# A change to a kernel

A Trainium2 kernel in Tile. Each change is traced through the code before it is run; then its result is given, and at the end why.

## The inputs

The reference program's inputs, by name, type and shape:

~~~text
x: float32 [16, 384, 16, 16]
L0_conv_qk_w: float32 [768, 384]
L0_conv_alpha: float32 [1, 12, 1, 1]
L0_conv_beta: float32 [1, 12, 1, 1]
L0_conv_gamma: float32 [1, 12, 1, 1]
L1_conv_dw_w: float32 [384, 1, 7, 7]
L1_conv_dw_b: float32 [384]
L1_conv_ln_g: float32 [384]
L1_conv_ln_b: float32 [384]
L1_conv_w1: float32 [384, 1536]
L1_conv_b1: float32 [1536]
L1_conv_grn_g: float32 [1536]
L1_conv_grn_b: float32 [1536]
L1_conv_w2: float32 [1536, 384]
L1_conv_b2: float32 [384]
L2_conv_fusion_w: float32 [384, 768]
L2_conv_fusion_b: float32 [384]
L2_conv_ln_w: float32 [384]
L2_conv_ln_b: float32 [384]
L3_conv_bn1_w: float32 [384]
L3_conv_bn1_b: float32 [384]
L3_conv_bn1_m: float32 [384]
L3_conv_bn1_v: float32 [384]
L3_conv_cw1: float32 [384, 384]
L3_conv_cb1: float32 [384]
L3_conv_dw: float32 [384, 1, 3, 3]
L3_conv_db: float32 [384]
L3_conv_bn2_w: float32 [384]
L3_conv_bn2_b: float32 [384]
L3_conv_bn2_m: float32 [384]
L3_conv_bn2_v: float32 [384]
L3_conv_cw2: float32 [384, 384]
L3_conv_cb2: float32 [384]
L3_conv_qkv_w: float32 [1152, 384]
L3_conv_proj_w: float32 [384, 384]
L3_conv_proj_b: float32 [384]
L3_conv_ln_w: float32 [384]
L3_conv_ln_b: float32 [384]
L3_conv_mlp_w1: float32 [384, 1536]
L3_conv_mlp_b1: float32 [1536]
L3_conv_mlp_w2: float32 [1536, 384]
L3_conv_mlp_b2: float32 [384]
~~~

## The kernel

This version passes the check below. Parts that the changes do not touch are left out, as marked.

~~~python
from contextlib import ExitStack
import concourse.bass as bass
import concourse.tile as tile
from concourse import mybir
from concourse.bass import ts
from concourse.masks import make_identity
from concourse._compat import with_exitstack
F32 = mybir.dt.float32
AF = mybir.ActivationFunctionType
ALU = mybir.AluOpType
AX = mybir.AxisListType
PSUM = bass.MemoryType.PSUM
P = 128
C = 384
NC = C // P
NB = 2
NF = 8
HW = 16
S = HW * HW
N = NF * S
HD = 32
NPAIR = C // (2 * HD)
FF = 4 * C
NFC = FF // P
BLK = 512
NBLK = N // BLK
NIP = NBLK
NQC = N // P
ADDS = ((4, 4, 4, 4), (4, 4, 4, 4))
XB, YB, SB = 12, 2, 22
TB = BLK // P
RB = 2 * HW
HD3 = 48
MOST = 1e18
NJ = 4
PJ = 2 * HD3
NZ = PJ + 2
_VECS = [
    ("alpha", 1), ("beta", 1), ("gamma", 1),
    ("L1_dw_w", 49), ("L1_dw_b", 1), ("L1_ln_g", 1), ("L1_ln_b", 1), ("L1_b2", 1),
    ("L2_fusion_b", 1), ("L2_ln_w", 1), ("L2_ln_b", 1),
    ("L3_bn1_w", 1), ("L3_bn1_b", 1), ("L3_bn1_m", 1), ("L3_bn1_v", 1), ("L3_cb1", 1),
# ... lines 43 to 46 left out
_WIDE = ["L1_b1", "L1_grn_g", "L1_grn_b", "L3_mlp_b1"]
_COL, _NCOL = {}, 0
# ... lines 49 to 54 left out
class InOrder:
    def __init__(self, tc, engine):
        self.tc, self.engine, self.last = tc, engine, None
    def __getattr__(self, name):
        make = getattr(self.engine, name)
        def pinned(*args, **kw):
            self.last = self.tc.keep_in_program_order(make(*args, **kw))
            return self.last
        return pinned
class Op:
    def __init__(self, engine, length, after=(), takes=(), gives=(), makes=None, lag=0.15, table=None):
        self.engine, self.length, self.after, self.lag = engine, length, after, lag
        self.takes, self.gives, self.makes, self.table = takes, gives, makes, table
        self.ready = None
class Plan:
    def __init__(self, room):
        self.room = {tag: [0.0] * n for tag, n in room.items()}
        self.free_at = {e: 0.0 for e in ("PE", "ACT", "DVE", "SP")}
        self.made, self.table = {}, None
    def start(self, op):
        at = self.free_at.get(op.engine, 0.0)
        for a in op.after:
            a = a if isinstance(a, Op) else self.made.get(a)
            if a is None or a.ready is None:
                return None
            at = max(at, a.ready)
        for tag, n in op.takes:
            free = self.room[tag]
            if len(free) < n:
                return None
            at = max(at, free[n - 1])
        if op.table and op.table != self.table:
            at += 1.3
        return at
    def run(self, op):
        at = self.start(op)
        assert at is not None
        for tag, n in op.takes:
            del self.room[tag][:n]
        if op.engine:
            self.free_at[op.engine] = at + op.length
        op.ready = at + op.length + op.lag
        for tag, n in op.gives:
            self.room[tag] = sorted(self.room[tag] + [op.ready] * n)
        if op.makes:
            self.made[op.makes] = op
        self.table = op.table or self.table
    def level(self):
        at = max(self.free_at.values())
        self.free_at = {e: at for e in self.free_at}
    def step(self, task):
        if task.head is None or self.start(task.head) is None:
            return False
        self.run(task.head)
        task.advance()
        return True
    def all(self, tasks, slack):
        while True:
            starts = []
            for t in tasks:
                at = None if t.head is None else self.start(t.head)
                if at is not None:
                    starts.append((at, t.rank, t))
            if not starts:
                assert all(t.head is None for t in tasks), [t.name for t in tasks if t.head]
                return
            first = min(starts, key=lambda s: s[:2])[0] + slack
            self.step(min((s for s in starts if s[0] <= first), key=lambda s: (s[1], s[0]))[2])
class Task:
    def __init__(self, name, rank, ops):
        self.name, self.rank, self.ops = name, rank, ops
        self.head = next(ops, None)
    def advance(self):
        self.head = next(self.ops, None)
def channel_means(dve, pool, X, cols, b):
    parts = pool.tile([P, NC, NBLK], F32, tag="parts", name=f"parts_{b}")
    gm = pool.tile([P, NC], F32, tag="gm", name=f"gm_{b}")
    def part(n):
        dve.tensor_reduce(parts[:, :, n], X[b][n], AX.X, ALU.add)
    def whole():
        dve.tensor_reduce(gm, parts, AX.X, ALU.add)
        dve.scalar_tensor_tensor(gm, gm, -1.0 / N, cols("gamma"), ALU.mult, ALU.mult)
    return gm, [*(lambda n=n: part(n) for n in range(NBLK)), whole]
def attention_general(tc, X, L0, block, col, cols, ident, first_loads):
    nc = tc.nc
    with ExitStack() as actx:
        wqp = actx.enter_context(tc.tile_pool(name="wqp", bufs=1))
        wqk_sb = wqp.tile([P, NC, 2, C], F32, name="wqk_sb")
        first_loads(wqk_sb)
        vp = actx.enter_context(tc.tile_pool(name="vp", bufs=NQC))
        qkp = actx.enter_context(tc.tile_pool(name="qkp", bufs=2))
        ep = actx.enter_context(tc.tile_pool(name="ep", bufs=2))
        np_ = actx.enter_context(tc.tile_pool(name="np", bufs=4))
        sp = actx.enter_context(tc.tile_pool(name="sp", bufs=2))
        ps1 = actx.enter_context(tc.tile_pool(name="ps1", bufs=2, space=PSUM))
        ps2 = actx.enter_context(tc.tile_pool(name="ps2", bufs=2, space=PSUM))
        psa = actx.enter_context(tc.tile_pool(name="psa", bufs=2, space=PSUM))
        def bank(name):
            return ps1.tile([P, BLK], F32, tag="bank", name=name)
        for b in range(NB):
            V = []
            for t in range(NQC):
                pt = bank(f"vt_{b}_{t}")
                for c in range(NC):
                    nc.tensor.transpose(
                        pt[:, ts(c, P)], X[b][t // TB][:, c, ts(t % TB, P)], ident
                    )
                v = vp.tile([P, NPAIR, 3, HD], F32, tag="v", name=f"v_{b}_{t}")
# ... lines 163 to 173 left out
            for pr in range(NPAIR):
                g, half = pr // 2, pr % 2
                q = qkp.tile([P, N], F32, tag="q", name=f"q_{b}_{pr}")
                k = qkp.tile([P, N], F32, tag="k", name=f"k_{b}_{pr}")
# ... lines 178 to 201 left out
                mx = sp.tile([P, 2 * NQC, NBLK], F32, tag="mx", name=f"mx_{b}_{pr}")
# ... lines 203 to 213 left out
                nm = sp.tile([P, 2 * NQC], F32, tag="nm", name=f"nm_{b}_{pr}")
# ... lines 215 to 217 left out
                nmT = sp.tile([2 * NQC, P], F32, tag="nmT", name=f"nmT_{b}_{pr}")
# ... lines 219 to 226 left out
                for n in range(NBLK):
                    av = psa.tile([P, BLK], F32, tag="av", name=f"av_{b}_{pr}_{n}")
                    for t in range(NQC):
                        st = ps2.tile([P, 2, BLK], F32, tag="st", name=f"st_{b}_{pr}_{n}_{t}")
# ... lines 231 to 239 left out
                        e = ep.tile([P, 2, BLK], F32, tag="e", name=f"e_{b}_{pr}_{n}_{t}")
                        nc.scalar.activation(e, st, AF.Exp)
                        for j in range(2):
                            nc.tensor.matmul(
# ... lines 244 to 246 left out
                                start=(t == 0),
                                stop=(t == NQC - 1),
                            )
                    if half == 0:
                        va[n] = np_.tile([P, BLK], F32, tag="va", name=f"va_{b}_{g}_{n}")
                        dn[n] = np_.tile([P, BLK], F32, tag="dn", name=f"dn_{b}_{g}_{n}")
                    for j in range(2):
                        at = slice(64 * half + HD * j, 64 * half + HD * (j + 1))
                        nc.scalar.copy(va[n][at, :], av[96 * j : 96 * j + HD, :])
                        nc.scalar.copy(dn[n][at, :], av[HD * (j + 1) : HD * (j + 2), :])
                    if half == 1:
                        xg = np_.tile([P, BLK], F32, tag="xg", name=f"xg_{b}_{g}_{n}", bufs=1)
                        nc.scalar.activation(
                            xg,
                            X[b][n][:, g, :],
                            AF.Identity,
                            scale=col("alpha", g),
                            bias=gm[:, g : g + 1],
                        )
                        nc.vector.reciprocal(dn[n], dn[n])
                        nc.vector.tensor_tensor(va[n], va[n], dn[n], ALU.mult)
                        nc.vector.scalar_tensor_tensor(
                            L0[b][n][:, g, :], va[n], col("beta", g), xg, ALU.mult, ALU.add
                        )
def attention(tc, X, L0, block, small, col, cols, ident, ones, load_qk, banks, fill, bound):
    nc = tc.nc
    pe, act, dve = (InOrder(tc, e) for e in (nc.tensor, nc.scalar, nc.vector))
    units = [(b, g) for b in range(NB) for g in range(NC)]
    with ExitStack() as actx:
        pool = lambda name, bufs, **kw: actx.enter_context(tc.tile_pool(name=name, bufs=bufs, **kw))
        wqk_sb = pool("wqp", 1).tile([P, NC, 2, C], F32, name="wqk_sb")
# ... lines 278 to 283 left out
        def bank2(name):
            return pst.tile([P, 2, BLK], F32, tag="st", name=name)
        banks.append(lambda name: bank2(name)[:, 0, :])
        fill(-1)
        def projections(b, g):
            made = {w: [None] * NBLK for w in "qkv"}
            u = b * NC + g
            def qk(j, n):
                w = "qk"[j]
                pp = bank2(f"p{w}_{u}_{n}")
                for c in range(NC):
                    pe.matmul(
                        pp[:, 0, :],
                        wqk_sb[:, c, j, ts(g, P)],
                        X[b][n][:, c, :],
                        start=(c == 0),
                        stop=(c == NC - 1),
                    )
                o = made[w][n] = small(f"{w}_{u}_{n}")
                (act.copy if j == 0 else dve.tensor_copy)(o, pp[:, 0, :])
            def values(n):
                pp = bank2(f"pv_{u}_{n}")
                for t in range(TB):
                    pe.transpose(pp[:, 0, ts(t, P)], X[b][n][:, g, ts(t, P)], ident)
                o = made["v"][n] = small(f"v_{u}_{n}")
                act.copy(o, pp[:, 0, :])
            step = lambda f, *a: lambda: f(*a)
            early = [step(qk, 1, 0), step(qk, 0, 0), step(values, 0)]
            for n in range(1, NBLK):
                early += [step(qk, 1, n), step(values, n)]
            late = [step(qk, 0, n) for n in range(1, NBLK)]
            return made, early, late
        due = {}
        def unit(u, made, gm):
            b, g = units[u]
            q, keys, v = made["q"], made["k"], made["v"]
            adds = ADDS[b]
            acc, sums, rs = {}, {}, {}
            def scores(n, t):
                es = []
                for i in range(2):
                    es.append(ep.tile([P, 2, BLK], F32, tag="e", name=f"e_{u}_{n}_{t}_{i}"))
                sts = [bank2(f"st_{u}_{n}_{t}_{i}") for i in range(2)]
                for h in range(4):
                    rows = slice(HD * h, HD * (h + 1))
                    pe.matmul(
                        sts[h // 2][:, h % 2, :],
                        keys[t // TB][rows, ts(t % TB, P)],
                        q[n][rows, :],
                        start=True,
                        stop=True,
                    )
                for i in range(2):
                    act.activation(es[i], sts[i], AF.Exp, scale=HD**-0.5)
                return es
            def weighted(n, t, es):
                if t == 0:
                    acc["av"] = pacc.tile([P, BLK], F32, tag="av", name=f"av_{u}_{n}")
                for h in range(4):
                    pe.matmul(
                        acc["av"][HD * h : HD * (h + 1), :],
                        v[t // TB][:, (t % TB) * P + HD * h : (t % TB) * P + HD * (h + 1)],
                        es[h // 2][:, h % 2, :],
                        start=(t == 0),
                        stop=(t == NQC - 1),
                    )
                at = t % adds[n]
                for i in range(2):
                    if at == 0:
                        sums[i] = es[i]
                    elif at == 1:
                        s = sp.tile([P, 2, BLK], F32, tag="s", name=f"s_{u}_{n}_{t}_{i}")
                        dve.tensor_tensor(s, sums[i], es[i], ALU.add)
                        sums[i] = s
                    else:
                        dve.tensor_tensor(sums[i], sums[i], es[i], ALU.add)
                k = (u * NBLK + n) * NQC + t
                if at == adds[n] - 1:
                    parts = 1 if t == NQC - 1 else adds[n]
                    for i in range(parts):
                        due.setdefault(k + 2 + i, []).append(
                            lambda i=i, summed=dict(sums): weights(
                                n, t, summed, ts(i, BLK // parts)
                            )
                        )
                for f in due.pop(k, ()):
                    f()
                if t == NQC - 1:
                    va = op.tile([P, BLK], F32, tag="va", name=f"va_{u}_{n}")
                    act.activation(va, acc["av"], AF.Copy, scale=1.0)
                    xg = op.tile([P, BLK], F32, tag="xg", name=f"xg_{u}_{n}")
                    act.activation(
                        xg, X[b][n][:, g, :], AF.Identity, scale=col("alpha", g), bias=gm
                    )
                    due[k + 2].append(lambda: finish(n, va, xg))
                    due.setdefault(k + 5, []).append(lambda: reciprocals(n))
            def weights(n, t, summed, at):
                if t == adds[n] - 1 and at.start == 0:
                    acc["dn"] = pacc.tile([P, BLK], F32, tag="dn", name=f"dn_{u}_{n}")
                for h in range(4):
                    pe.matmul(
                        acc["dn"][HD * h : HD * (h + 1), at],
                        ones[:, :HD],
                        summed[h // 2][:, h % 2, at],
                        start=(t == adds[n] - 1 and at.start == 0),
                        stop=(t == NQC - 1),
                    )
            def finish(n, va, xg):
                if g == 0:
                    L0[b][n] = block(f"l0_{b}_{n}")
                k = u * NBLK + n
                r = op.tile([P, BLK], F32, tag="r", name=f"r_{u}_{n}")
                act.activation(r, acc["dn"], AF.Identity, accum_out=bound[:, 0, k : k + 1])
                dve.reciprocal(r, r)
                rs[n] = r
                dve.tensor_tensor(va, va, r, ALU.mult)
                dve.scalar_tensor_tensor(
                    L0[b][n][:, g, :], va, col("beta", g), xg, ALU.mult, ALU.add
                )
            def reciprocals(n):
                k = u * NBLK + n
                junk = op.tile([P, BLK], F32, tag="junk", name=f"junk_{u}_{n}", bufs=1)
                act.activation(junk, rs.pop(n), AF.Identity, accum_out=bound[:, 1, k : k + 1])
            return scores, weighted
        means = [channel_means(dve, op, X, cols, b) for b in range(NB)]
        for b, (_, steps) in enumerate(means):
            for i, s in enumerate(steps):
                due[b * NC * NBLK * NQC - 36 * b + 3 * i] = [s]
        made, early, late_steps = projections(*units[0])
        for s in early:
            s()
        before = None
        for u, (b, g) in enumerate(units):
            steps = late_steps
            scores, weighted = unit(u, made, means[b][0][:, g : g + 1])
            if u + 1 < len(units):
                made, early, late_steps = projections(*units[u + 1])
                steps = steps + early
            for n in range(NBLK):
                for t in range(NQC):
                    es = scores(n, t)
                    if before:
                        before()
                    before = lambda f=weighted, a=(n, t, es): f(*a)
                    if t % 4 == 0 and steps:
                        steps.pop(0)()
                    fill((u * NBLK + n) * NQC + t)
            assert not steps
        before()
        for k in sorted(due):
            for f in due[k]:
                f()
        banks.pop()
@with_exitstack
def conv_seq_kernel(
    ctx: ExitStack,
    tc: tile.TileContext,
    x: bass.AP,
    wqk: bass.AP,
    vecs: bass.AP,
    w1: bass.AP,
    w2: bass.AP,
    fusion_wT: bass.AP,
# ... lines 447 to 455 left out
):
    nc = tc.nc
    fast = unsafe is not None
    const = ctx.enter_context(tc.tile_pool(name="const", bufs=1))
    blocks = ctx.enter_context(tc.tile_pool(name="blocks", bufs=XB))
    def block(name, tag="x"):
        return blocks.tile([P, NC, BLK], F32, tag=tag, name=name, bufs=XB if tag == "x" else YB)
    X = {b: [block(f"x_{b}_{n}") for n in range(NBLK)] for b in range(NB)}
    vec = const.tile([P, _NCOL], F32, name="vec")
    mk = const.tile([P, NZ + PJ], F32, name="mk")
    def load_x(b, n):
        nc.sync.dma_start(X[b][n], x[:, b, ts(n, BLK)].rearrange("(c p) n -> p c n", p=P))
    def load_qk(t, groups=range(NC)):
        for g in groups:
            for j in range(2):
                nc.sync.dma_start(
                    t[:, :, j, ts(g, P)], wqk[:, j, ts(g, P)].rearrange("(c p) o -> p c o", p=P)
                )
    def first_loads(t):
        load_qk(t, [0])
        for n in range(NBLK):
            load_x(0, n)
        load_qk(t, range(1, NC))
        nc.sync.dma_start(mk, masks)
        for n in range(NBLK):
            load_x(1, n)
    nc.scalar.dma_start(vec, vecs)
    ident = const.tile([P, P], F32, name="ident")
    make_identity(nc, ident)
    ones = const.tile([P, P], F32, name="ones")
    nc.vector.memset(ones, 1.0)
    def col(name, c, k=0):
        at, n = _COL[name]
        return vec[:, at + c * n + k : at + c * n + k + 1]
    def cols(name, n=NC):
        at, _ = _COL[name]
        return vec[:, at : at + n]
    def constant(value, name):
        t = const.tile([P, 1], F32, name=name)
        nc.vector.memset(t, value)
        return t
# ... lines 497 to 499 left out
    for k, bias in (("L3_bn1_", None), ("L3_bn2_", "L3_db")):
        sc = const.tile([P, NC], F32, name=f"sc_{k}")
        sh = const.tile([P, NC], F32, name=f"sh_{k}")
# ... lines 503 to 512 left out
    (sc1, sh1), (sc2, sh2) = bn
    dw3 = const.tile([P, NC, 9], F32, name="dw3")
# ... lines 515 to 520 left out
    fb = const.tile([P, NC], F32, name="fb")
    cb1 = const.tile([P, NC], F32, name="cb1")
    bound = const.tile([P, 2, NB * NC * NBLK], F32, name="bound")
# ... lines 524 to 526 left out
    def open_pool(name, bufs, **kw):
        pools[name] = ctx.enter_context(tc.tile_pool(name=name, bufs=bufs, **kw))
    def small(name):
        return pools["s"].tile([P, BLK], F32, tag="s", name=name)
    def mm(name):
        return banks[-1](name)
    def load(pool, name, src, shape, pn=P):
        t = pools[pool].tile([P, *shape], F32, tag=pool, name=name)
        nc.sync.dma_start(t[:pn], src.rearrange("(k p) o -> p k o", p=pn))
        return t
    def vector(n, **kw):
        return Op("DVE", 0.1 + 0.00104 * n, **kw)
    def scalar(n, **kw):
        return Op("ACT", 0.3 + 0.0007 * n, **kw)
    def tensor(n, **kw):
        return Op("PE", 0.00168 * n, **kw)
    plan = Plan({"s": SB, "mm": 8, "x": XB - 2 * NBLK, "y": YB, "wa": NC, "wb": NC})
    L0 = {b: [None] * NBLK for b in range(NB)}
    Y, W = {}, {}
    FG = FF // NC
    NG = FG // P
    def weights(pool, w, k, first):
        yield Op("SP", 2.5, takes=[(pool, 1)], makes=(pool, first, k), lag=0.0 if pool == "wa" and first + k == 0 else 3.0)
        W[pool, first, k] = (
            load(pool, f"{pool}_{first}_{k}", w[:, ts(k, FG)], (NC, FG))
            if pool == "wa"
            else load(pool, f"{pool}_{first}_{k}", w[ts(k, FG), :], (NG, C))
        )
# ... lines 555 to 568 left out
    def fusion_bias():
        yield tensor(NC, takes=[("mm", 1)])
        pm = mm("pm")
        pe.matmul(pm[:, :NC], ones, cols("L2_fusion_b"), start=True, stop=True)
        fm = pools["tiny"].tile([P, 1], F32, tag="fm1", name="fm1")
        yield vector(NC, gives=[("mm", 1)])
        dve.tensor_reduce(fm, pm[:, :NC], AX.X, ALU.add)
        yield vector(NC)
        dve.scalar_tensor_tensor(
            fb, fm.to_broadcast([P, NC]), -1.0 / C, cols("L2_fusion_b"), ALU.mult, ALU.add
        )
    def prepare():
        for k in range(2):
            fw = pools["tiny"].tile([P, NC], F32, tag="fm", name=f"fm_{k}")
            yield vector(NC * C, after=[("fw", k)])
            dve.tensor_reduce(fw, W["fw"][k], AX.X, ALU.add)
            yield vector(NC)
            dve.tensor_scalar(fw, fw, 1.0 / C, None, ALU.mult)
            yield vector(NC * C, makes=("fw ready", k))
            dve.tensor_tensor(
                W["fw"][k], W["fw"][k], fw.unsqueeze(2).to_broadcast([P, NC, C]), ALU.subtract
# ... lines 590 to 601 left out
        yield vector(NC, gives=[("mm", 1)])
        dve.tensor_tensor(cb1, pb[:, :NC], cols("L3_cb1"), ALU.add)
        yield vector(NC * C, makes="ca ready")
        dve.tensor_tensor(
            W["ca"], W["ca"], sc1.unsqueeze(2).to_broadcast([P, NC, C]), ALU.mult
        )
    def safety():
        yield vector(2 * NB * NC * NBLK)
        top = pools["tiny"].tile([P, 1], F32, tag="top", name="top")
        dve.tensor_reduce(top, bound, AX.XY, ALU.max)
        yield tensor(P, takes=[("mm", 1)])
        pt = mm("pt")
        pe.transpose(pt[:1, :P], top, ident)
        yield vector(P, gives=[("mm", 1)])
        flag = pools["tiny"].tile([1, 1], F32, tag="flag", name="flag")
# ... lines 617 to 620 left out
        dve.tensor_copy(unsafe, flag)
    def depthwise(y, src, weight, bias, taps, last, **kw):
        r = taps // 2
        s3, y3 = (t.rearrange("p (h w) -> p h w", w=RB) for t in (src, y))
        init = scalar(BLK, **kw)
        yield init
        act.activation(y, src, AF.Identity, scale=weight(r * taps + r), bias=bias)
        for dy in range(-r, r + 1):
            h0, h1 = max(0, -dy), HW - max(0, dy)
            for dx in range(-r, r + 1):
                if dy == 0 and dx == 0:
                    continue
                c0, c1 = max(0, -dx) * 2, (HW - max(0, dx)) * 2
                o = y3[:, h0:h1, c0:c1]
                end = dy == r and dx == r
                yield vector((h1 - h0) * (c1 - c0), after=[init], makes=last if end else None)
                dve.scalar_tensor_tensor(
                    o,
                    s3[:, h0 + dy : h1 + dy, c0 + 2 * dx : c1 + 2 * dx],
                    weight((dy + r) * taps + dx + r),
                    o,
                    ALU.mult,
                    ALU.add,
                )
    def convolutions():
        todo = [(0, 0, 0), (0, 1, 0), (0, 0, 1), (0, 0, 2), (0, 1, 1), (0, 1, 2)]
        todo += [(b, i, c) for b in range(NB) for i in range(NBLK) for c in range(NC)][YB * NC :]
        for b, i, c in todo:
            if c == 0:
                tag = "y" if b == 0 or i < YB else "x"
                after = [] if tag == "y" else [("x4", 0, NBLK - 1)]
                yield Op(None, 0.0, after=after, takes=[(tag, 1)], lag=0.0)
                Y[b, i] = block(f"y_{b}_{i}", tag)
            yield from depthwise(
                Y[b, i][:, c, :],
                L0[b][i][:, c, :],
                lambda k: col("L1_dw_w", c, k),
                col("L1_dw_b", c),
                7,
                ("y", b, i, c),
            )
    def paired(t):
        return t.rearrange("p (s f) -> p s f", f=2)
    def wide(t):
        return t.unsqueeze(1).to_broadcast([P, NC, BLK])
    def centred(d, src, name, after):
        a = vector(BLK, after=after, takes=[("s", 3)])
        yield a
        s = [small(f"s{k}_{name}") for k in range(NC)]
        dve.tensor_tensor(s[0], src[:, 0, :], src[:, 1, :], ALU.add)
        a = vector(BLK)
        yield a
        dve.tensor_tensor(s[0], s[0], src[:, 2, :], ALU.add)
        m = tensor(BLK, after=[a], takes=[("mm", 1)])
        yield m
# ... lines 676 to 678 left out
        yield a
        dve.scalar_tensor_tensor(d, wide(su), -1.0 / C, src, ALU.mult, ALU.add)
        return s, a
    def scaled(d, eps, name, after, s=None):
        sq = []
        for c in range(NC):
            sq.append(scalar(BLK, after=after, takes=[("s", 3)] if c == 0 and not s else []))
            yield sq[c]
            if not s:
                s = [small(f"s{k}_{name}") for k in range(NC)]
            act.activation(s[c], d[:, c, :], AF.Square)
        for c in range(1, NC):
            a = vector(BLK, after=sq[: c + 1])
            yield a
            dve.tensor_tensor(s[0], s[0], s[c], ALU.add)
        m = tensor(BLK, after=[a], takes=[("mm", 1)])
        yield m
# ... lines 696 to 698 left out
        yield a
        act.activation(s[1], sv, AF.Sqrt, scale=1.0 / C, bias=eps)
        a = Op("DVE", 3.3, after=[a])
        yield a
        dve.reciprocal(s[1], s[1])
        a = vector(NC * BLK, gives=[("s", 3)])
        yield a
        dve.tensor_tensor(d, d, wide(s[1]), ALU.mult)
        return a
    def affine(d, w, b, after):
        made = []
        for c in range(NC):
            made.append(scalar(BLK, after=[after]))
            yield made[c]
            act.activation(
                d[:, c, :], d[:, c, :], AF.Identity, scale=col(w, c), bias=col(b, c)
            )
        return made
    def hidden(d, first, bias, name, after, turn, done, last, extra=None):
        hid, made = [], []
# ... lines 719 to 745 left out
        return hid, made
    def second(hid, first, name, ready, last, before=None):
        po = []
        for f in range(NFC):
# ... lines 750 to 769 left out
    def layer1(b, i):
# ... lines 771 to 775 left out
        gx = pools["tiny"].tile([P, 2, NFC], F32, tag="gx", name=f"gx_{n}")
        squares = []
        def norms(f, h):
            for k in range(2):
                sq = Op("ACT", 0.6)
                yield sq
                junk = pools["tiny"].tile([P, S], F32, tag="junk", name=f"junk_{n}_{f}_{k}", bufs=1)
                act.activation(
                    junk, paired(h)[:, :, k], AF.Square, accum_out=gx[:, k, f : f + 1]
                )
            squares.append(sq)
        hid, _ = yield from hidden(
            y, 2 * b, "L1_b1", n, ds, order[b, i, 0], ("hid", b, i, 0), i == NBLK - 1, norms
        )
# ... lines 790 to 794 left out
        gs = pools["tiny"].tile([P, 2], F32, tag="gs", name=f"gs_{n}")
# ... lines 796 to 800 left out
        ready = Op("DVE", 1.0, after=[m], gives=[("mm", 1)])
        yield ready
        gm = pools["tiny"].tile([P, 2], F32, tag="gmean", name=f"gmean_{n}")
# ... lines 804 to 835 left out
    def centred_later(n, b, i):
        a = Op(None, 0.0, after=[("y", b, i, c) for c in range(NC)], lag=0.0)
        yield a
        return (yield from centred(Y[b, i], Y[b, i], n, [a]))
# ... lines 840 to 843 left out
        yield vector(n, after=after)
# ... lines 845 to 878 left out
    def layer2(b, i):
        n = f"l2_{b}_{i}"
        a = Op(None, 0.0, after=[("x1", b, i)], takes=[("x", 3)], lag=0.0)
        yield a
        xv = L0[b][i]
        t, ex, ey = (block(f"{k}_{n}") for k in ("t", "ex", "ey"))
        edges = yield from sobel(xv, t, ex, ey, [a])
        made = []
        for c in range(NC):
            for k, e in enumerate((ex, ey)):
                m = tensor(
                    NC * BLK,
                    after=[edges[k], ("fw ready", k)],
                    takes=[("mm", 1)] if k == 0 else [],
                )
# ... lines 894 to 896 left out
                for j in range(NC):
                    pe.matmul(
                        pf,
                        W["fw"][k][:, j, ts(c, P)],
                        e[:, j, :],
                        start=(k == 0 and j == 0),
                        stop=(k == 1 and j == NC - 1),
                    )
            made.append(scalar(BLK, after=[m], gives=[("mm", 1)]))
            yield made[c]
            act.activation(t[:, c, :], pf, AF.Identity, bias=fb[:, c : c + 1])
        a = yield from scaled(t, eps5, n, made)
        for c in range(NC):
            g = scalar(BLK, after=[a], table="gelu")
            yield g
            act.activation(
                t[:, c, :], t[:, c, :], AF.Gelu, scale=col("L2_ln_w", c), bias=col("L2_ln_b", c)
            )
        yield vector(NC * BLK, after=[g], gives=[("x", 3)], makes=("x2", b, i))
        dve.tensor_tensor(xv, xv, t, ALU.add)
    def layer3a(b, i):
        n = f"l3a_{b}_{i}"
        a = Op(None, 0.0, after=[("x2", b, i), "ca ready", "cb"], takes=[("x", 2)], lag=0.0)
        yield a
        h, g = block(f"h_{n}"), block(f"g_{n}")
        made = []
        for c in range(NC):
            m = tensor(NC * BLK, after=[a], takes=[("mm", 1)])
            yield m
            pc = mm(f"pc_{n}_{c}")
            for k in range(NC):
                pe.matmul(
                    pc,
                    W["ca"][:, k, ts(c, P)],
                    L0[b][i][:, k, :],
                    start=(k == 0),
                    stop=(k == NC - 1),
                )
            made.append(scalar(BLK, after=[m], gives=[("mm", 1)]))
            yield made[c]
            act.activation(h[:, c, :], pc, AF.Identity, bias=cb1[:, c : c + 1])
        for c in range(NC):
            yield from depthwise(
                g[:, c, :],
                h[:, c, :],
                lambda k: dw3[:, c, k : k + 1],
                sh2[:, c : c + 1],
                3,
                ("g", b, i, c),
                after=[made[c]],
            )
        for c in range(NC):
            m = tensor(
                NC * BLK, after=[("g", b, i, k) for k in range(NC)], takes=[("mm", 1)]
            )
            yield m
            pd = mm(f"pd_{n}_{c}")
            for k in range(NC):
                pe.matmul(
                    pd, W["cb"][:, k, ts(c, P)], g[:, k, :], start=(k == 0), stop=(k == NC - 1)
                )
            yield vector(
                BLK,
                after=[m],
                gives=[("mm", 1)] + ([("x", 2)] if c == NC - 1 else []),
                makes=("x3", b, i) if c == NC - 1 else None,
            )
            xv = L0[b][i][:, c, :]
            dve.scalar_tensor_tensor(xv, pd, col("L3_cb2", c), xv, ALU.add, ALU.add)
    def phi(o, t, s, pn, m):
        s = s[:pn, : t.shape[-1]]
        a = scalar(BLK, after=[m], gives=[("mm", 1)])
        yield a
        act.activation(s, t, AF.Square, bias=minus1[:pn])
        a = scalar(BLK, after=[a], table="exp")
        yield a
        act.activation(o, s, AF.Exp, scale=-0.5, bias=half1[:pn])
        return a
    def layer3b(b, i):
        n = f"l3b_{b}_{i}"
        xv = L0[b][i]
        a = Op(
            None, 0.0, after=[("x3", b, i), ("qkv", 2), "pw"], takes=[("s", 9)], lag=0.0
        )
        yield a
        kvs, sums = [], []
        for k in range(2):
            kps, vts, waits = [], [], []
# ... lines 985 to 1069 left out
        act.activation(z, pz, AF.Identity, bias=eps6)
# ... lines 1071 to 1099 left out
        for c in range(NC):
# ... lines 1101 to 1109 left out
            yield vector(
                BLK, after=[m], gives=[("mm", 1)], makes=("x4", b, i) if c == NC - 1 else None
            )
            xc = xv[:, c, :]
            dve.scalar_tensor_tensor(xc, pp, col("L3_proj_b", c), xc, ALU.add, ALU.add)
    def layer3c(b, i):
        n = f"l3c_{b}_{i}"
        a = Op(None, 0.0, after=[("x4", b, i)], takes=[("x", 1)], lag=0.0)
        yield a
        d = block(f"d_{n}")
        s, a = yield from centred(d, L0[b][i], n, [a])
        a = yield from scaled(d, eps5, n, [a], s)
        ds = yield from affine(d, "L3_ln_w", "L3_ln_b", a)
        last = i == NBLK - 1
        hid, made = yield from hidden(
            d, 2 * b + 1, "L3_mlp_b1", n, ds, order[b, i, 1], ("hid", b, i, 1), last
        )
        po, m = yield from second(hid, 2 * b + 1, n, made, last)
        for c in range(NC):
            a = vector(
# ... lines 1130 to 1136 left out
            dve.scalar_tensor_tensor(
                o, po[c], col("L3_mlp_b2", c), L0[b][i][:, c, :], ALU.add, ALU.add
            )
            yield Op("SP", 0.1, after=[a], gives=[("s", 1)], lag=2.5)
            nc.sync.dma_start(out[b, i, ts(c, P), :], o)
    turns = [(b, i, k) for b in range(NB) for k in range(2) for i in range(NBLK)]
    order = {t: (("hid", *turns[k - 1]) if k else None) for k, t in enumerate(turns)}
    bias = Task("bias", 0, fusion_bias())
    conv = Task("conv", 90, convolutions())
    def chain(*parts):
        for p in parts:
            yield from p
    tasks = []
    for b in range(NB):
        for i in range(NBLK):
            tasks.append(Task(f"mid_{b}_{i}", 10, chain(layer2(b, i), layer3a(b, i), layer3b(b, i))))
            tasks.append(Task(f"l3c_{b}_{i}", 30, layer3c(b, i)))
            tasks.append(Task(f"l1_{b}_{i}", 20, layer1(b, i)))
    lead = next(t for t in tasks if t.name == "l1_0_0")
    if fast:
        open_pool("s", SB)
        open_pool("tiny", 2)
        def fill(t):
            if t < 0:
                while plan.step(bias):
                    pass
            if ("y", 0, YB - 1, NC - 1) not in plan.made:
                if t >= 2 * TB * TB and t % 8:
                    assert plan.step(conv)
            elif t % 2:
                plan.step(lead)
        attention(
            tc, X, L0, block, small, col, cols, ident, ones, first_loads, banks, fill, bound
        )
    else:
        attention_general(tc, X, L0, block, col, cols, ident, first_loads)
        open_pool("s", SB)
        open_pool("tiny", 2)
    open_pool("wa", NC, reuse_waits="tile")
    open_pool("wb", NC, reuse_waits="tile")
    open_pool("wm", 7, reuse_waits="tile")
    open_pool("wp", 1, reuse_waits="tile")
    open_pool("mm", 8, space=PSUM, reuse_waits="tile")
    banks[:] = [lambda name: pools["mm"].tile([P, BLK], F32, tag="mm", name=name)]
    if not fast:
        while plan.step(bias):
            pass
    plan.level()
    sets = [(w1, w2), (mlp_w1, mlp_w2)] * NB
    def mlp_weights(pool, which):
        return Task(
            f"{pool}_{which[0]}",
            0,
            chain(
                *(
                    weights(pool, sets[s][pool == "wb"], k, s)
                    for s in which
                    for k in range(NC)
                )
            ),
        )
    loads = [mlp_weights("wa", [0]), mlp_weights("wb", [0]), Task("wm", 0, middle_weights())]
    loads += [mlp_weights(pool, range(1, 2 * NB)) for pool in ("wa", "wb")]
    tasks = loads + [Task("prepare", 1, prepare())] + tasks + [conv]
    if fast:
        tasks.append(Task("safety", 99, safety()))
    plan.all(tasks, 0.2)
_OUT = ((NB, NIP, C, BLK), "float32")
def _layout(i):
    import numpy as np
    def rows(v):
        return np.ascontiguousarray(v)
    a = {}
    x = np.asarray(i["x"]).reshape(NB, NIP, 2, C, HW, HW)
    a["x"] = rows(x.transpose(3, 0, 1, 4, 5, 2)).reshape(C, NB, N)
    a["wqk"] = rows(np.asarray(i["L0_conv_qk_w"]).T).reshape(C, 2, C)
    def perch(name):
        v = np.asarray(i[name])
        if name in ("L0_conv_alpha", "L0_conv_beta", "L0_conv_gamma"):
            v = np.repeat(v.reshape(-1), HD)
        v = v.reshape(-1, P, v.size // (NFC * P if v.size == FF else C))
        return v.transpose(1, 0, 2).reshape(P, -1)
    full = {n: "L0_conv_" + n for n in ("alpha", "beta", "gamma")}
    names = [n for n, _ in _VECS] + _WIDE
    a["vecs"] = rows(
        np.concatenate(
            [perch(full.get(n) or n.replace("_", "_conv_", 1)) for n in names], axis=1
        )
    )
# ... lines 1226 to 1240 left out
def kernel(**inputs):
    import numpy as np
    import concourse.bacc as bacc
    from concourse.bass_utils import run_bass_kernel_spmd
    nc = bacc.Bacc("TRN2", target_bir_lowering=False, num_devices=1)
    arrays, args = {}, []
    for name, a in _layout(inputs).items():
        arrays[f"in_{name}_dram"] = a
        args.append(
            nc.dram_tensor(
# ... lines 1251 to 1254 left out
    args.append(
        nc.dram_tensor(
# ... lines 1257 to 1259 left out
    with tile.TileContext(nc) as tc:
        with tc.tile_pool(name="choice", bufs=1) as pool:
            unsafe = pool.tile([1, 1], mybir.dt.int32, name="unsafe")
# ... lines 1263 to 1271 left out
~~~

## The check

Each version is built for the chip and then run in the instruction-level simulator with its race detector on. The run must end, and the outputs must be finite and agree with the reference within bounds. A version can fail by a data race, a semaphore race, a deadlock, NaN or inf, wrong values, a read of memory that it has not written, or a refusal by the build. The simulator fills memory that was never written with NaN and refuses most reads of bytes that still belong to an earlier tile. Tile gives a tile its slot at its first write; tiles of one tag take their slots in the order in which the code first writes them, while other ready work may be reordered; a deadlock over slots is found when the kernel is built.

## Change 1, to the kernel above

~~~diff
--- before.py
+++ after.py
@@ -26,6 +26,7 @@
 NBLK = N // BLK
 NIP = NBLK
 NQC = N // P
+FIRST = NBLK * NQC // 2 + 12
 ADDS = ((4, 4, 4, 4), (4, 4, 4, 4))
 XB, YB, SB = 12, 2, 22
 TB = BLK // P
@@ -301,16 +302,18 @@
                     )
                 o = made[w][n] = small(f"{w}_{u}_{n}")
                 (act.copy if j == 0 else dve.tensor_copy)(o, pp[:, 0, :])
+                return 2.7 - 0.6 * j
             def values(n):
                 pp = bank2(f"pv_{u}_{n}")
                 for t in range(TB):
                     pe.transpose(pp[:, 0, ts(t, P)], X[b][n][:, g, ts(t, P)], ident)
                 o = made["v"][n] = small(f"v_{u}_{n}")
                 act.copy(o, pp[:, 0, :])
+                return 0.5
             step = lambda f, *a: lambda: f(*a)
             early = [step(qk, 1, 0), step(qk, 0, 0), step(values, 0)]
-            for n in range(1, NBLK):
-                early += [step(qk, 1, n), step(values, n)]
+            early += [step(qk, 1, 1), step(qk, 1, 2), step(values, 1)]
+            early += [step(qk, 1, 3), step(values, 2), step(values, 3)]
             late = [step(qk, 0, n) for n in range(1, NBLK)]
             return made, early, late
         due = {}
@@ -318,7 +321,7 @@
             b, g = units[u]
             q, keys, v = made["q"], made["k"], made["v"]
             adds = ADDS[b]
-            acc, sums, rs = {}, {}, {}
+            acc, sums = {}, {}
             def scores(n, t):
                 es = []
                 for i in range(2):
@@ -376,7 +379,6 @@
                         xg, X[b][n][:, g, :], AF.Identity, scale=col("alpha", g), bias=gm
                     )
                     due[k + 2].append(lambda: finish(n, va, xg))
-                    due.setdefault(k + 5, []).append(lambda: reciprocals(n))
             def weights(n, t, summed, at):
                 if t == adds[n] - 1 and at.start == 0:
                     acc["dn"] = pacc.tile([P, BLK], F32, tag="dn", name=f"dn_{u}_{n}")
@@ -394,16 +396,19 @@
                 k = u * NBLK + n
                 r = op.tile([P, BLK], F32, tag="r", name=f"r_{u}_{n}")
                 act.activation(r, acc["dn"], AF.Identity, accum_out=bound[:, 0, k : k + 1])
-                dve.reciprocal(r, r)
-                rs[n] = r
-                dve.tensor_tensor(va, va, r, ALU.mult)
-                dve.scalar_tensor_tensor(
-                    L0[b][n][:, g, :], va, col("beta", g), xg, ALU.mult, ALU.add
-                )
-            def reciprocals(n):
-                k = u * NBLK + n
-                junk = op.tile([P, BLK], F32, tag="junk", name=f"junk_{u}_{n}", bufs=1)
-                act.activation(junk, rs.pop(n), AF.Identity, accum_out=bound[:, 1, k : k + 1])
+                def invert(i):
+                    dve.reciprocal(r[:, ts(i, P)], r[:, ts(i, P)])
+                def scale():
+                    junk = op.tile([P, BLK], F32, tag="junk", name=f"junk_{u}_{n}", bufs=1)
+                    act.activation(junk, r, AF.Identity, accum_out=bound[:, 1, k : k + 1])
+                    dve.tensor_tensor(va, va, r, ALU.mult)
+                def put():
+                    dve.scalar_tensor_tensor(
+                        L0[b][n][:, g, :], va, col("beta", g), xg, ALU.mult, ALU.add
+                    )
+                todo = [*(lambda i=i: invert(i) for i in range(TB)), scale, put]
+                for i, f in enumerate(todo):
+                    due.setdefault((k + 1) * NQC + 2 + i, []).append(f)
             return scores, weighted
         means = [channel_means(dve, op, X, cols, b) for b in range(NB)]
         for b, (_, steps) in enumerate(means):
@@ -422,16 +427,17 @@
             for n in range(NBLK):
                 for t in range(NQC):
                     es = scores(n, t)
+                    added = 0.0
                     if before:
                         before()
                     before = lambda f=weighted, a=(n, t, es): f(*a)
-                    if t % 4 == 0 and steps:
-                        steps.pop(0)()
-                    fill((u * NBLK + n) * NQC + t)
+                    if t in (0, 4, 8) and steps:
+                        added = steps.pop(0)()
+                    fill((u * NBLK + n) * NQC + t, added)
             assert not steps
         before()
-        for k in sorted(due):
-            for f in due[k]:
+        while due:
+            for f in due.pop(min(due)):
                 f()
         banks.pop()
 @with_exitstack
@@ -642,22 +648,36 @@
                     ALU.mult,
                     ALU.add,
                 )
+    def together(*parts):
+        parts = [[next(p), p] for p in parts]
+        while parts:
+            for p in list(parts):
+                yield p[0]
+                p[0] = next(p[1], None)
+                if p[0] is None:
+                    parts.remove(p)
     def convolutions():
-        todo = [(0, 0, 0), (0, 1, 0), (0, 0, 1), (0, 0, 2), (0, 1, 1), (0, 1, 2)]
-        todo += [(b, i, c) for b in range(NB) for i in range(NBLK) for c in range(NC)][YB * NC :]
-        for b, i, c in todo:
-            if c == 0:
-                tag = "y" if b == 0 or i < YB else "x"
-                after = [] if tag == "y" else [("x4", 0, NBLK - 1)]
-                yield Op(None, 0.0, after=after, takes=[(tag, 1)], lag=0.0)
-                Y[b, i] = block(f"y_{b}_{i}", tag)
-            yield from depthwise(
-                Y[b, i][:, c, :],
-                L0[b][i][:, c, :],
-                lambda k: col("L1_dw_w", c, k),
-                col("L1_dw_b", c),
-                7,
-                ("y", b, i, c),
+        todo = [[(0, 0, 0), (0, 1, 0)], [(0, 0, 1), (0, 0, 2)], [(0, 1, 1), (0, 1, 2)]]
+        todo += [[(b, i, c) for c in range(NC)] for b in range(NB) for i in range(NBLK)][YB:]
+        for chunks in todo:
+            for b, i, c in chunks:
+                if c == 0:
+                    tag = "y" if b == 0 or i < YB else "x"
+                    after = [] if tag == "y" else [("x4", 0, NBLK - 1)]
+                    yield Op(None, 0.0, after=after, takes=[(tag, 1)], lag=0.0)
+                    Y[b, i] = block(f"y_{b}_{i}", tag)
+            yield from together(
+                *(
+                    depthwise(
+                        Y[b, i][:, c, :],
+                        L0[b][i][:, c, :],
+                        lambda k, c=c: col("L1_dw_w", c, k),
+                        col("L1_dw_b", c),
+                        7,
+                        ("y", b, i, c),
+                    )
+                    for b, i, c in chunks
+                )
             )
     def paired(t):
         return t.rearrange("p (s f) -> p s f", f=2)
@@ -935,16 +955,20 @@
             made.append(scalar(BLK, after=[m], gives=[("mm", 1)]))
             yield made[c]
             act.activation(h[:, c, :], pc, AF.Identity, bias=cb1[:, c : c + 1])
-        for c in range(NC):
-            yield from depthwise(
-                g[:, c, :],
-                h[:, c, :],
-                lambda k: dw3[:, c, k : k + 1],
-                sh2[:, c : c + 1],
-                3,
-                ("g", b, i, c),
-                after=[made[c]],
-            )
+        yield from together(
+            *(
+                depthwise(
+                    g[:, c, :],
+                    h[:, c, :],
+                    lambda k, c=c: dw3[:, c, k : k + 1],
+                    sh2[:, c : c + 1],
+                    3,
+                    ("g", b, i, c),
+                    after=[made[c]],
+                )
+                for c in range(NC)
+            )
+        )
         for c in range(NC):
             m = tensor(
                 NC * BLK, after=[("g", b, i, k) for k in range(NC)], takes=[("mm", 1)]
@@ -1156,15 +1180,19 @@
     if fast:
         open_pool("s", SB)
         open_pool("tiny", 2)
-        def fill(t):
+        room = 0.0
+        def fill(t, added=0.0):
+            nonlocal room
             if t < 0:
                 while plan.step(bias):
                     pass
-            if ("y", 0, YB - 1, NC - 1) not in plan.made:
-                if t >= 2 * TB * TB and t % 8:
-                    assert plan.step(conv)
-            elif t % 2:
+                return
+            room = min(3.0, room + 2.2 + added - 2.28 * (t % 4 != 1) - 0.8 * (2 < t % NQC < 9))
+            if ("y", 0, 0, NC - 1) in plan.made and t % 4 == 0:
                 plan.step(lead)
+            while t >= FIRST and room > 0 and ("y", 0, YB - 1, NC - 1) not in plan.made:
+                assert plan.step(conv)
+                room -= 0.56
         attention(
             tc, X, L0, block, small, col, cols, ident, ones, first_loads, banks, fill, bound
         )
~~~

### Trace

1. The diff, in order.
 - `FIRST = NBLK * NQC // 2 + 12`: a new start index for the convolution.
 - `qk` and `values` return times, and `early` is reordered (tag "s").
 - `rs` and `reciprocals` are removed. `finish` keeps the `dn` read, while `invert`, `scale` and `put` are queued in `due` (tags "r", "va", "xg", "junk"; `bound`; L0).
 - Projections are popped at t in (0, 4, 8), and `fill` gets `added`.
 - The tail drain becomes `while due`.
 - `together` interleaves the depthwise generators, in `convolutions` (Y, L0) and in `layer3a` (h, g).
 - `fill` meters conv steps by `room`, and `lead` starts earlier.

2. Constants. N = 8 * 256 = 2048, NBLK = 4, NQC = 16, NC = 3. FIRST = 4 * 16 // 2 + 12 = 44. A unit has 64 iterations; unit 0 covers 0..63, unit 1 64..127, unit 2 128..191.

3. Projection order. Are all steps consumed, and each before use? A unit holds 3 late plus 9 early steps, and there are 3 * 4 = 12 pops, so `assert not steps` holds. q1, q2, q3 are made in n=0 and are first read in n=1, 2, 3. The first unit runs all of `early` up front. The new order still makes every k, v and q0 before the next unit.

4. Tag "s" with SB = 22. At the end of n=3 there live 8 k/v tiles, one q and 9 tiles of the next unit, 18 in all. With the three visible `s` tiles of `centred` for `lead`, that is 21. The rest of `layer1` is partly left out. The visible count fits.

5. Delayed normalisation. For unit 0, n=0, `weighted(0, 15)` has index 15. `due[k + 2].append(lambda: finish(n, va, xg))` puts `finish` at 17, behind the last `weights` on `dn`. Then `due.setdefault((k + 1) * NQC + 2 + i, [])` with k=0 gives indices 18..21 for `invert`, 22 for `scale` and 23 for `put`. All keys lie above the one being popped, so each is met later. The four `invert` slices of 128 cover the 512 columns before `scale` reads `r`. `weighted` of index j runs through `before()` in loop iteration j+1, so `put` is issued in iteration 24.

6. The drain. The last `finish` adds keys while draining; `while due: for f in due.pop(min(due))` picks them up. Iterating a fixed sorted list would have missed them, so this loop closes that question. The bufs of `op` are in left-out lines, and nothing is concluded about them.

7. Who writes L0 before conv reads it? Channel c of L0[0][n] comes from unit c, and its `put` is issued in iteration 64c + 16n + 24. That gives (n0, c0) 24, (n1, c0) 40, (n0, c1) 88, (n0, c2) 152, (n1, c2) 168. Conv begins at t=44, so the first group, (0,0,0) and (0,1,0), is safe.

8. Conv operation count. The first group yields two `Op(None, ...)` and two depthwise parts of 1 + 48 operations: 100 steps. `together` then opens (0,0,1) and (0,0,2) side by side. Step 101 emits the init of (0,0,1), and step 102 emits `act.activation(y, src, AF.Identity, ...)` with `src` = `L0[0][0][:, 2, :]`. In the old serial order that init was step 2 + 147 + 1 = 150, at seven steps per eight iterations from 33, near t=204, past 152. Does step 102 now come at t >= 152?

9. Room until 44. The increment is 2.2 at t%4 == 1 and -0.08 otherwise, less 0.8 for t%16 in 3..8, plus `added`. One n sums to 35.2 - 27.36 - 4.8 = 3.04 plus added. The cap of 3.0 binds often before 44: room is 3 at t=41, then 2.92, 2.84, and 2.76 at t=44. Five steps run there (2.76 / 0.56 = 4.93).

10. After 44, room ends every fill at or below zero and the largest increment is 2.62, so the cap never binds. Steps done equal the ceiling of the running maximum of S / 0.56, with S = 2.76 at t=44.
 - t=45..47: S = 4.80.
 - n=3 of unit 0 adds 3.04 + 2.1 + 0.5 + 0.5: 10.94 after t=63.
 - Unit 1 adds 4 * 3.04 + 21.2 = 33.36 (added: 8.1, 5.3, 4.7, 3.1): 44.30 after t=127.
 - Unit 2, n=0 adds 3.04 + 8.1: 55.44 after t=143, with a maximum of 55.60 at t=141, which is 100 steps.
 - t=144 adds -0.08 + 2.1 = 2.02: S = 57.46, and 57.46 / 0.56 = 102.6, so 103 steps.
 Step 102 therefore runs in `fill(144)`.

11. Does any line hold it back? `while t >= FIRST and room > 0 ...: assert plan.step(conv)` has no test on L0, and the init in `convolutions` has no `after`. The (n0, c2) writer is `put` at index 9 * 16 + 2 + 5 = 151, iteration 152. Even `finish` of that block is at index 145, iteration 146. So the read is traced eight iterations before the only write of those bytes. A later write cannot supply an earlier read; the dependency it gets is write-after-read.

12. What lies there? `L0[b][n] = block(...)` gives L0[0][0] one of the "x" slots. XB is 12 and the eight X blocks occupy the others while still in use, so this slot is fresh, and only channels 0 and 1 have been written by then (iterations 24 and 88). Channel 2 holds never-written bytes, filled with NaN. The init and the first taps of (0,0,2) read them into Y[0, 0].

13. Remaining places. `lambda k, c=c` binds the channel, needed because the parts interleave. In `layer3a`, each part waits for its own `made[c]`, and g's channels are disjoint. Group three, (0,1,1) and (0,1,2), starts 98 steps after step 100, well past 168. `lead` starts only after ("y", 0, 0, NC - 1).

14. Weighing. The early read in step 11 is fixed by Python-time arithmetic, so it is met on every schedule. It is a read of an unwritten part of an SBUF tile; NaN in Y[0, 0] ranks second. The other places close. The forecast is a failure by a read of never-written memory.

Verdict before the run: it reads memory that it has not written, or goes out of bounds (chance of passing: 6 in 100).

### Result

The version read memory that it had not written, or went out of bounds.

~~~text
RuntimeError: Attempt to read data for sbuf tensor l0_0_0_606 (id: 100) accessed memory that's uninitialized
~~~

## Trying a fix

Steps 10 to 12 found it: `l0_0_0_606` (id: 100) is the block `l0_0_0`, `L0[0][0]`, whose channel 2 conv step 102 reads in `fill(144)`, before the `put` of iteration 152. The second group must wait for that write; a gate in `fill` keeps the interleaving.

~~~diff
--- before.py
+++ after.py
@@ -1191,5 +1191,9 @@
             if ("y", 0, 0, NC - 1) in plan.made and t % 4 == 0:
                 plan.step(lead)
-            while t >= FIRST and room > 0 and ("y", 0, YB - 1, NC - 1) not in plan.made:
+            while (
+                t >= (((NC - 1) * NBLK + 1) * NQC + 8 if ("y", 0, 1, 0) in plan.made else FIRST)
+                and room > 0
+                and ("y", 0, YB - 1, NC - 1) not in plan.made
+            ):
                 assert plan.step(conv)
                 room -= 0.56
~~~

Step 100 makes ("y", 0, 1, 0), so step 101 waits for t >= 152, where `before()` has already issued the `put`. The third group lies 98 steps later, past 168. The cap on `room` may drop a few steps; the planner runs any remaining conv later. The gate adds no tiles. What remains is the early `lead`: its visible "s" peak is 21 of 22, but left-out lines could hide a slot fault. Chance of passing: 83 in 100.

The patched version passed the check.

The pass confirms that holding conv until iteration 152 puts the first read behind `put`; the patched version was not run on a chip. The patch cures the fault, with slightly more order than needed. "The second group must wait for that write" is too wide: (0,0,1) reads channel 1, written in iteration 88. While the two parts stay interleaved, step 102 comes right behind step 101, so step 101 is the only one that the gate holds without need. The third group has no gate of its own: the last `put` that it needs comes in iteration 168, and only its step count puts it past that.

## Why change 1 failed

The deciding rule comes from the code and the message: a read issued before the first write of its bytes finds them uninitialized. In the passing kernel, serial order and a fixed rate protected the init; no check did.

The result on a chip would be harmed (not run): by the code's order, stale SBUF bytes would enter `Y[0, 0]`.

The trace in hindsight. The trace's forecast was right. Steps 8 to 11 decided it: the step count, the `room` sum and the iteration of `put` hold when recounted. Step 11 has a false phrase: "the only write of those bytes". `layer2` later runs `dve.tensor_tensor(xv, xv, t, ALU.add)` on the same block; `put` is the first write, which is what the argument needs. In step 12 the eight X blocks do not "occupy the others": they take eight of the other eleven slots, and the slot of `L0[0][0]` is fresh because the twelve slots leave four that no X block uses. In step 14 "The other places close" says too much, since step 6 concluded nothing about the bufs of `op` and step 4 counted only the visible tiles. The pool slots left open in steps 4 and 6 rest partly on left-out lines; the patch leaves those lines as they are but may let `lead` start later, so its pass shows that they build and run in the simulator at the patched pace only.

To carry over. When a change interleaves work that was serial, alters its pace or delays the writes that it reads, recount for each new first read the iteration that issues it against the iteration that issues the first write of those bytes, since the old order and pace may have been the only protection.
